# Giving each output store its own completion semaphore in a raw-Bass attention and MoE block kernel

A Trainium2 kernel in raw Bass, reviewed for correctness before it was run.

## The reference

~~~python
import numpy as np
import jax
import jax.numpy as jnp
def _softmax(x, axis=-1):
    return jax.nn.softmax(x, axis=axis)
def _gelu(x):
    return jax.nn.gelu(x, approximate=True)
def _silu(x):
    return jax.nn.silu(x)
def _sigmoid(x):
    return jax.nn.sigmoid(x)
def _layernorm(x, axis=-1, eps=1e-05):
    m = jnp.mean(x, axis=axis, keepdims=True)
    v = jnp.var(x, axis=axis, keepdims=True)
    return (x - m) / jnp.sqrt(v + eps)
def _scatter_add(tgt, idx, src, axis=0):
    return tgt.at[idx].add(src)
def _segment_sum(src, seg, n):
    return jax.ops.segment_sum(src, seg, n)
kernel_name = 'mk_sandwich_d1_jaxref_r8_6a6fe5'
def setup_inputs(seed: int=0):
    np.random.seed(seed)
    _w = jnp.asarray
    def _L0_attn_setup():
        import jax, jax.numpy as jnp
        import numpy as np
        import math
        H = 16
        SEG = 128
        DIL = 2
        def hilbert_perm(M: int) -> jnp.ndarray:
            g = int(math.ceil(math.sqrt(M)))
            grid = np.arange(g * g).reshape(g, g)
            grid[1::2] = grid[1::2, ::-1]
            flat = grid.reshape(-1)
            flat = flat[flat < M][:M]
            return jnp.asarray(flat, dtype=jnp.int32)
        key = jax.random.key(seed)
        kx, kq, ko = jax.random.split(key, 3)
        B, M, D = (4, 512, 128)
        x = jax.random.normal(kx, (B, M, D), dtype=jnp.float32)
        w_qkv = jax.random.normal(kq, (3 * D, D), dtype=jnp.float32) * D ** (-0.5)
        w_out = jax.random.normal(ko, (D, D), dtype=jnp.float32) * D ** (-0.5)
        return {'x': x, 'w_qkv': w_qkv, 'w_out': w_out}
    _L0_attn_in = _L0_attn_setup()
    def _L0_ffn_setup():
        import jax, jax.numpy as jnp
        import numpy as np
        D = 128
        F = 128
        E = 8
        K = 2
        B, T = (2, 256)
        def _moe_forward(x, router_w, w1, w2, shared_gate_up, shared_down, shared_gate_w):
            b, t, d = x.shape
            xf = x.reshape(-1, d)
            n = xf.shape[0]
            logits = xf @ router_w
            probs = jax.nn.softmax(logits, axis=-1)
            topw, topi = jax.lax.top_k(probs, K)
            combine = jnp.zeros((n, E), dtype=probs.dtype).at[jnp.arange(n)[:, None], topi].add(topw)
            h = jax.nn.silu(jnp.einsum('nd,edf->nef', xf, w1))
            ye = jnp.einsum('nef,efd->ned', h, w2)
            routed = jnp.einsum('ne,ned->nd', combine, ye)
            gu = xf @ shared_gate_up
            gate, up = (gu[:, :F], gu[:, F:])
            shared = jax.nn.silu(gate) * up @ shared_down
            shared = jax.nn.sigmoid(xf @ shared_gate_w) * shared
            return (routed + shared).reshape(b, t, d)
        key = jax.random.key(seed)
        ks = jax.random.split(key, 7)
        std = 0.02
        x = jax.random.normal(ks[0], (B, T, D), dtype=jnp.float32)
        router_w = jax.random.normal(ks[1], (D, E), dtype=jnp.float32) * std
        w1 = jax.random.normal(ks[2], (E, D, F), dtype=jnp.float32) * std
        w2 = jax.random.normal(ks[3], (E, F, D), dtype=jnp.float32) * std
        shared_gate_up = jax.random.normal(ks[4], (D, 2 * F), dtype=jnp.float32) * std
        shared_down = jax.random.normal(ks[5], (F, D), dtype=jnp.float32) * std
        shared_gate_w = jax.random.normal(ks[6], (D, 1), dtype=jnp.float32) * std
        return {'x': x, 'router_w': router_w, 'w1': w1, 'w2': w2, 'shared_gate_up': shared_gate_up, 'shared_down': shared_down, 'shared_gate_w': shared_gate_w}
    _L0_ffn_in = _L0_ffn_setup()
    _d = {'L0_attn_x': _L0_attn_in['x'], 'L0_attn_w_qkv': _L0_attn_in['w_qkv'], 'L0_attn_w_out': _L0_attn_in['w_out'], 'L0_ffn_router_w': _L0_ffn_in['router_w'], 'L0_ffn_w1': _L0_ffn_in['w1'], 'L0_ffn_w2': _L0_ffn_in['w2'], 'L0_ffn_shared_gate_up': _L0_ffn_in['shared_gate_up'], 'L0_ffn_shared_down': _L0_ffn_in['shared_down'], 'L0_ffn_shared_gate_w': _L0_ffn_in['shared_gate_w']}
    _x0 = _d['L0_attn_x']
    _d['L0_attn_x'] = jax.random.normal(jax.random.fold_in(jax.random.key(seed), 1), (4, 512, 128), dtype=_x0.dtype)
    del _x0
    return _d
def reference(L0_attn_x, L0_attn_w_qkv, L0_attn_w_out, L0_ffn_router_w, L0_ffn_w1, L0_ffn_w2, L0_ffn_shared_gate_up, L0_ffn_shared_down, L0_ffn_shared_gate_w):
    def _L0_attn_ref(x, w_qkv, w_out):
        import jax, jax.numpy as jnp
        import numpy as np
        import math
        H = 16
        SEG = 128
        DIL = 2
        def hilbert_perm(M: int) -> jnp.ndarray:
            g = int(math.ceil(math.sqrt(M)))
            grid = np.arange(g * g).reshape(g, g)
            grid[1::2] = grid[1::2, ::-1]
            flat = grid.reshape(-1)
            flat = flat[flat < M][:M]
            return jnp.asarray(flat, dtype=jnp.int32)
        B, M, Dm = x.shape
        hd = Dm // H
        scale = hd ** (-0.5)
        S = M // SEG
        qkv = x @ w_qkv.T
        qkv = qkv.reshape(B, M, 3, H, hd)
        q = qkv[:, :, 0].transpose(0, 2, 1, 3)
        k = qkv[:, :, 1].transpose(0, 2, 1, 3)
        v = qkv[:, :, 2].transpose(0, 2, 1, 3)
        perm = hilbert_perm(M)
        qh = q[:, :, perm]
        kh = k[:, :, perm]
        vh = v[:, :, perm]
        qh = qh.reshape(B, H, S, SEG, hd)
        kd = kh.reshape(B, H, S, SEG, hd)[:, :, :, ::DIL]
        vd = vh.reshape(B, H, S, SEG, hd)[:, :, :, ::DIL]
        scores = jnp.einsum('bhsqd,bhskd->bhsqk', qh * scale, kd)
        attn = jax.nn.softmax(scores, axis=-1)
        o = jnp.einsum('bhsqk,bhskd->bhsqd', attn, vd)
        o = o.reshape(B, H, M, hd).transpose(0, 2, 1, 3).reshape(B, M, Dm)
        return o @ w_out.T
    def _L0_ffn_ref(x, router_w, w1, w2, shared_gate_up, shared_down, shared_gate_w):
        import jax, jax.numpy as jnp
        import numpy as np
        D = 128
        F = 128
        E = 8
        K = 2
        B, T = (2, 256)
        def _moe_forward(x, router_w, w1, w2, shared_gate_up, shared_down, shared_gate_w):
            b, t, d = x.shape
            xf = x.reshape(-1, d)
            n = xf.shape[0]
            logits = xf @ router_w
            probs = jax.nn.softmax(logits, axis=-1)
            topw, topi = jax.lax.top_k(probs, K)
            combine = jnp.zeros((n, E), dtype=probs.dtype).at[jnp.arange(n)[:, None], topi].add(topw)
            h = jax.nn.silu(jnp.einsum('nd,edf->nef', xf, w1))
            ye = jnp.einsum('nef,efd->ned', h, w2)
            routed = jnp.einsum('ne,ned->nd', combine, ye)
            gu = xf @ shared_gate_up
            gate, up = (gu[:, :F], gu[:, F:])
            shared = jax.nn.silu(gate) * up @ shared_down
            shared = jax.nn.sigmoid(xf @ shared_gate_w) * shared
            return (routed + shared).reshape(b, t, d)
        return _moe_forward(x, router_w, w1, w2, shared_gate_up, shared_down, shared_gate_w)
    x = L0_attn_x
    x = x + _layernorm(_L0_attn_ref(_layernorm(x, axis=-1), L0_attn_w_qkv, L0_attn_w_out), axis=-1)
    x = x + _layernorm(_L0_ffn_ref(_layernorm(x, axis=-1), L0_ffn_router_w, L0_ffn_w1, L0_ffn_w2, L0_ffn_shared_gate_up, L0_ffn_shared_down, L0_ffn_shared_gate_w), axis=-1)
    return x
_drawn_inputs = setup_inputs
def setup_inputs(seed=0):
    import zlib
    import numpy as np
    out = dict(_drawn_inputs(seed))
    spreads = {}
    factors = {}
    for name, (base, spread) in spreads.items():
        noise = np.random.default_rng([zlib.crc32(name.encode()), seed]).standard_normal(out[name].shape)
        drawn = base * np.exp(spread * noise) if base else spread * noise
        out[name] = jnp.asarray(drawn.astype(out[name].dtype))
    for name, factor in factors.items():
        out[name] = (out[name] * factor).astype(out[name].dtype)
    return out
~~~

## The kernel before

This version failed with a semaphore race:

~~~text
SemaphoreRace: DVE (I-2903) waits for semaphore $108 stored >= 16, which can be met by SP (I-60) (incremented it to 16) and also by SP (I-62) (incremented it to 32): on hardware the wait may pass after either.
~~~

~~~python
from contextlib import ExitStack
import concourse.bass as bass
from concourse import mybir
F32 = mybir.dt.float32
F32R = mybir.dt.float32r
U32 = mybir.dt.uint32
ACT = mybir.ActivationFunctionType
ALU = mybir.AluOpType
AX = mybir.AxisListType
P = 128
B, T, D = 4, 512, 128
NT = T // P
H, HD = 16, 8
G = 4
HG = H // G
KEYS = 64
KB = NT * KEYS
SNAKE = 23
E = 8
RC = E + 2
VW = 2 * (HD + 1)
QSCALE = float(HD) ** -0.5
EPS = 1e-5
MROW = 96
C_ID, C_SEL = 0, P
C_HM = C_SEL + G * 8 * 32
C_ONE = C_HM + HG
C_VM = C_ONE + G * HG
C_VB = C_VM + 2
C_IO = C_VB + VW
C_END = C_IO + E
def snake_parts():
    rows = T // SNAKE
    return rows - rows % 2, rows * SNAKE
def sh_count(m):
    b, k = divmod(m, E + 2)
    return (E + 1) * b + (1 if k <= 1 else k)
def program(nc, x, w_qkv, w_out, router_w, w1, w2, gate_up, down, gate_w, consts, out):
    rows, tail = snake_parts()
    with ExitStack() as ctx:
        def sb(name, shape, dt=F32):
            return ctx.enter_context(nc.sbuf_tensor(name, shape, dt))
        def sem(name):
            return ctx.enter_context(nc.semaphore(name))
        cst = sb("cst", [P, C_END])
        sel = sb("sel", [P, G, 8, 32], F32R)
        X = sb("X", [P, B, NT, D])
        XN = sb("XN", [P, 2, NT, D])
        xTh = sb("xTh", [P, T], F32R)
        xTl = sb("xTl", [P, T], F32R)
        wqkv_n = sb("wqkv_n", [P, 3, D])
        wqkvh = sb("wqkvh", [P, 3, D], F32R)
        wqkvl = sb("wqkvl", [P, 3, D], F32R)
        wout_n = sb("wout_n", [P, D])
        woT = sb("woT", [P, D])
        qch = sb("qch", [P, T], F32R)
        qcl = sb("qcl", [P, T], F32R)
        kch = sb("kch", [P, KB], F32R)
        kcl = sb("kcl", [P, KB], F32R)
        xkh = sb("xkh", [P, NT, P], F32R)
        xkl = sb("xkl", [P, NT, P], F32R)
        Qs = sb("Qs", [P, 2, G, T], F32R)
        Ks = sb("Ks", [P, G, KB], F32R)
        Kb = sb("Kb", [P, 2, G, NT, HG, KEYS], F32R)
        Vb = sb("Vb", [P, 2, NT, 8, VW])
        negm = sb("negm", [P, 2, NT, H])
        Mq = sb("Mq", [P, 2, NT, P], F32R)
        Pr = sb("Pr", [P, 4, 4, P])
        rden = sb("rden", [P, 2, 2, 2 * H])
        O = sb("O", [P, 2, NT, D])
        oT = sb("oT", [P, T])
        TR = sb("TR", [P, B, NT, D])
        X3 = sb("X3", [P, NT, D])
        XH = sb("XH", [P, B, T], F32R)
        XL = sb("XL", [P, B, T], F32R)
        w1n = sb("w1n", [P, E, D])
        w1h = sb("w1h", [P, E, D], F32R)
        w1l = sb("w1l", [P, E, D], F32R)
        w2n = sb("w2n", [P, E, D])
        gun = sb("gun", [P, 2, D])
        guh = sb("guh", [P, 2, D], F32R)
        gul = sb("gul", [P, 2, D], F32R)
        dwn = sb("dwn", [P, D])
        rwn = sb("rwn", [P, RC])
        rwh = sb("rwh", [P, RC], F32R)
        rwl = sb("rwl", [P, RC], F32R)
        hs = sb("hs", [P, 4, T])
        acc = sb("acc", [P, B, NT, D])
        LG = sb("LG", [P, B, NT, RC])
        DL = sb("DL", [P, B, NT, E])
        EX = sb("EX", [P, B, NT, E])
        EZ = sb("EZ", [P, B, NT, 1])
        PB = sb("PB", [P, B, NT, E])
        M8 = sb("M8", [P, B, NT, 8])
        I8 = sb("I8", [P, B, NT, 8], U32)
        EQ = sb("EQ", [P, B, 2, NT, E])
        CW = sb("CW", [P, B, NT, E])
        nmx = sb("nmx", [P, B, 3, NT])
        SG = sb("SG", [P, B, NT])
        mh = sb("mh", [P, B, NT])
        FO = sb("FO", [P, 2, NT, D])
        ST = sb("ST", [P, 4, B, NT, 6])
        MV = sb("MV", [P, 4, B, NT, 2])
        LV = sb("LV", [P, 4, B, NT])
        Y0 = sb("Y0", [P, 4, B, NT])
        NA = sb("NA", [P, 4, B, 3, NT])
        RS = sb("RS", [P, 4, B, NT])
        NM = sb("NM", [P, 4, B, NT])
        nhalf = sb("nhalf", [P, NT])
        ps = [ctx.enter_context(nc.psum_tensor(f"bank{i}", [P, 512], F32)) for i in range(8)]
        S1, S2 = ps[0:2], ps[2:4]
        PA, PBk = ps[4], ps[5]
        PC, PD = ps[6], ps[7]
        names = ("ld_cst ld_wqkv ld_wout ld_w1 ld_w2 ld_gu ld_dwn ld_rw stored "
                 "selr kones vones mzero nhalf_set wT woT_ps wTh wTl woTr "
                 "w1hs w1ls guhs guls rwhs rwls rwz "
                 "xn xT_ps xh xl qc xk qh ql kc kh kl v_ps vb qs_ps qs ks_ps ks kb_d kb_p "
                 "s1 mx mq mT_ps mev s2 ex pv rd on oT_ps oTs y tr x3n x3T_ps x3h x3l rt lg "
                 "nx dl e8 ez sm rs8 pb m8 i8 eq eqs cw z1 sg "
                 "h sh hp ys ya f1 f2 mh_s step vs pw").split()
        S = {n: sem(n) for n in names}
        ld_x = [sem(f"ld_x{b}") for b in range(B)]
        st, ag, y0, rs, nm = ([sem(f"{n}{k}") for k in range(4)] for n in ("st", "ag", "y0_", "rs_", "nm_"))
        lv = [sem(f"lv{k}") for k in range(4)]
        ident = cst[:, C_ID:C_ID + P]
        x_v = x.rearrange("b (t p) d -> b p t d", p=P)
        out_v = out.rearrange("b (t p) d -> b p t d", p=P)
        def bank(t, n, w=P):
            return t[:, 0:n * w].rearrange("p (n w) -> p n w", n=n)
        def snake(src, dst):
            s = src[:, 0:rows * SNAKE].rearrange("p (r two c) -> p r two c", two=2, c=SNAKE)
            d = dst[:, 0:rows * SNAKE].rearrange("p (r two c) -> p r two c", two=2, c=SNAKE)
            return [(s[:, :, 0], d[:, :, 0]), (s[:, :, 1, ::-1], d[:, :, 1]), (src[:, tail:T], dst[:, tail:T])]
        block = ctx.enter_context(nc.Block())
        @block.sync
        def _(sp):
            sp.dma_start(cst[:], consts).then_inc(S["ld_cst"], 16)
            sp.dma_start(wqkv_n[:], w_qkv.rearrange("(c p) d -> p c d", p=P)).then_inc(S["ld_wqkv"], 16)
            for b in range(1, B):
                sp.dma_start(X[:, b], x_v[b]).then_inc(ld_x[b], 16)
            sp.dma_start(w1n[:], w1.rearrange("e d f -> d e f")).then_inc(S["ld_w1"], 16)
            sp.dma_start(w2n[:], w2.rearrange("e f d -> f e d")).then_inc(S["ld_w2"], 16)
            for b in range(B):
                sp.wait_ge(S["f2"], NT * (b + 1))
                sp.dma_start(out_v[b], FO[:, b % 2]).then_inc(S["stored"], 16)
            sp.wait_ge(S["stored"], 16 * B)
        @block.gpsimd
        def _(pool):
            nc.gpsimd.memset(nhalf[:], -0.5).then_inc(S["nhalf_set"], 1)
            nc.gpsimd.memset(rwn[:, E + 1:RC], 0.0).then_inc(S["rwz"], 1)
            nc.gpsimd.memset(Mq[:].bitcast(F32), 0.0).then_inc(S["mzero"], 1)
            def w_low(lo, full, hi, hs_, n, signal):
                pool.wait_ge(hs_, n)
                nc.gpsimd.tensor_tensor(lo, full, hi.bitcast(F32), ALU.subtract).then_inc(signal, 1)
            def k_blocks(b):
                pool.wait_ge(S["ld_cst"], 16)
                pool.wait_ge(S["ks"], 2 * b + 2)
                if b >= 2:
                    pool.wait_ge(S["s2"], 8 * (b - 1))
                shape = [MROW, NT, HG, KEYS]
                for g in (2, 3):
                    rows_ = Ks[0:MROW, g].bitcast(F32).rearrange("p (s k) -> p s k", s=NT)
                    nc.gpsimd.tensor_tensor(
                        Kb[0:MROW, b % 2, g], rows_.unsqueeze(2).to_broadcast(shape),
                        cst[0:MROW, C_HM:C_HM + HG].unsqueeze(1).unsqueeze(3).to_broadcast(shape),
                        ALU.mult).then_inc(S["kb_p"], 1)
            def key_columns(b):
                if b >= 1:
                    pool.wait_ge(S["v_ps"], b)
                for to, src, done in ((xkh, xTh, "xh"), (xkl, xTl, "xl")):
                    pool.wait_ge(S[done], 3 * (b + 1))
                    nc.gpsimd.tensor_copy(
                        to[:].rearrange("p s (two k) -> p s two k", two=2),
                        src[:, 0:T:2].rearrange("p (s k) -> p s k", s=NT).unsqueeze(2)
                        .to_broadcast([P, NT, 2, KEYS])).then_inc(S["xk"], 1)
            key_columns(0)
            k_blocks(0)
            w_low(rwl[:], rwn[:], rwh[:], S["rwhs"], 1, S["rwls"])
            key_columns(1)
            k_blocks(1)
            w_low(gul[:], gun[:], guh[:], S["guhs"], 1, S["guls"])
            w_low(w1l[:], w1n[:], w1h[:], S["w1hs"], 1, S["w1ls"])
            for b in range(2, B):
                key_columns(b)
                k_blocks(b)
            pool.wait_ge(S["nhalf_set"], 1)
            for b in range(B):
                pool.wait_ge(S["vs"], b + 1)
                nc.gpsimd.tensor_tensor(RS[:, 3, b], LV[:, 3, b], nhalf[:], ALU.pow).then_inc(S["pw"], 1)
        @block.tensor
        def _(pe):
            mm, tp = nc.tensor.matmul, nc.tensor.transpose
            def weights_T():
                pe.wait_ge(S["ld_cst"], 16)
                pe.wait_ge(S["ld_wqkv"], 16)
                for c in range(3):
                    i = tp(PA[:, c * P:(c + 1) * P], wqkv_n[:, c], ident)
                i.then_inc(S["wT"], 1)
                pe.wait_ge(S["ld_wout"], 16)
                tp(PBk[:, 0:P], wout_n[:], ident).then_inc(S["woT_ps"], 1)
            def x_T(b):
                pe.wait_ge(S["xn"], NT * (b + 1))
                if b == 0:
                    pe.wait_ge(S["wTh"], 1)
                    pe.wait_ge(S["wTl"], 1)
                else:
                    pe.wait_ge(S["ks"], 2 * b - 1)
                for t in range(NT):
                    i = tp(PA[:, t * P:(t + 1) * P], XN[:, b % 2, t], ident)
                i.then_inc(S["xT_ps"], 1)
            def split3(out_, wh, wl, vh, vl):
                mm(out_, wh, vh, start=True, stop=False)
                mm(out_, wl, vh, start=False, stop=False)
                return mm(out_, wh, vl, start=False, stop=True)
            def qkv(b):
                pe.wait_ge(S["xh"], 3 * (b + 1))
                pe.wait_ge(S["xl"], 3 * (b + 1))
                if b == 0:
                    pe.wait_ge(S["woTr"], 1)
                else:
                    pe.wait_ge(S["vb"], NT * b)
                split3(PBk[:], wqkvh[:, 0], wqkvl[:, 0], xTh[:], xTl[:]).then_inc(S["qc"], 1)
                split3(PA[:, 0:KB], wqkvh[:, 1], wqkvl[:, 1], xTh[:, 0:T:2], xTl[:, 0:T:2]).then_inc(S["kc"], 1)
            def values(b):
                pe.wait_ge(S["ks"], 2 * b + 2)
                pe.wait_ge(S["xk"], 2 * b + 2)
                for s in range(NT):
                    o = PBk[:, s * P:(s + 1) * P]
                    mm(o, xkh[:, s], wqkvh[:, 2], start=True, stop=False)
                    mm(o, xkh[:, s], wqkvl[:, 2], start=False, stop=False)
                    i = mm(o, xkl[:, s], wqkvh[:, 2], start=False, stop=True)
                i.then_inc(S["v_ps"], 1)
            def select(b):
                if b == 0:
                    pe.wait_ge(S["selr"], 1)
                pe.wait_ge(S["kh"], b + 1)
                pe.wait_ge(S["kl"], b + 1)
                pe.wait_ge(S["ql"], b + 1)
                for g in range(G):
                    if g == 1:
                        pe.wait_ge(S["qh"], b + 1)
                        pe.wait_ge(S["ql"], b + 1)
                    if g >= 2:
                        pe.wait_ge(S["qs"], G * b + g - 1)
                    o = (PA, PBk)[g % 2][0:MROW, :]
                    mm(o, sel[:, g, 0:3], qch[:], start=True, stop=False)
                    mm(o, sel[:, g, 2:5], qcl[:], start=False, stop=True).then_inc(S["qs_ps"], 1)
                for half in range(2):
                    pe.wait_ge(S["qs"], G * b + 3 + half)
                    for g in (0, 1):
                        o = (PA, PBk)[half][0:MROW, g * KB:(g + 1) * KB]
                        mm(o, sel[:, 2 * half + g, 4:7], kch[:], start=True, stop=False)
                        i = mm(o, sel[:, 2 * half + g, 5:8], kcl[:], start=False, stop=True)
                    i.then_inc(S["ks_ps"], 1)
            def scores_q(b, s):
                for half in range(2):
                    n = (b * NT + s) * 2 + half
                    if half == 0:
                        pe.wait_ge(S["qs"], G * (b + 1))
                        pe.wait_ge(S["kb_d"], HG * (b + 1))
                    else:
                        pe.wait_ge(S["kb_p"], 2 * (b + 1))
                    if n >= 2:
                        pe.wait_ge(S["mx"], n - 1)
                    for j in range(2):
                        g = 2 * half + j
                        i = mm(S1[n % 2][:, j * 256:(j + 1) * 256], Qs[0:MROW, b % 2, g, s * P:(s + 1) * P],
                               Kb[0:MROW, b % 2, g, s], start=True, stop=True)
                    i.then_inc(S["s1"], 1)
            def max_T(b):
                pe.wait_ge(S["mq"], 2 * (b + 1))
                if b == 1:
                    pe.wait_ge(S["on"], 2)
                if b >= 2:
                    pe.wait_ge(S["lg"], b - 1)
                for s in range(NT):
                    i = tp(PC[:, s * P:(s + 1) * P], Mq[:, b % 2, s].bitcast(F32), ident)
                i.then_inc(S["mT_ps"], 1)
            def scores_k(b, s):
                for half in range(2):
                    n = (b * NT + s) * 2 + half
                    pe.wait_ge(S["mev"], b + 1)
                    if b == 0 and s == 0 and half == 0:
                        pe.wait_ge(S["kones"], 2 * G)
                    if n >= 2:
                        pe.wait_ge(S["ex"], n - 1)
                    for j in range(4):
                        g, pr = 2 * half + j // 2, j % 2
                        i = mm(S2[n % 2][:, j * P:(j + 1) * P],
                               Kb[:, b % 2, g, s, 2 * pr:2 * pr + 2],
                               Qs[:, b % 2, g, s * P:(s + 1) * P], start=True, stop=True)
                    i.then_inc(S["s2"], 1)
            def attend(b, s):
                o = (PD, PC)[s // 2]
                if s == 0 and b >= 1:
                    pe.wait_ge(S["oTs"], b)
                if s == 2 and b >= 1:
                    pe.wait_ge(S["tr"], NT * b)
                if s == 2 and b == 0:
                    pe.wait_ge(S["mev"], 1)
                pe.wait_ge(S["vb"], NT * (b + 1))
                pe.wait_ge(S["vones"], 2)
                for half in range(2):
                    n = (b * NT + s) * 2 + half
                    pe.wait_ge(S["ex"], n + 1)
                    for j in range(4):
                        c = (s % 2) * 8 * VW + (half * 4 + j) * VW
                        i = mm(o[:, c:c + VW], Pr[:, n % 4, j], Vb[:, b % 2, s, half * 4 + j], start=True, stop=True)
                i.then_inc(S["pv"], 1)
            def project(b):
                pe.wait_ge(S["on"], 2 * (b + 1))
                if b >= 1:
                    pe.wait_ge(S["x3h"], b)
                    pe.wait_ge(S["x3l"], b)
                for s in range(NT):
                    i = tp(PD[:, s * P:(s + 1) * P], O[:, b % 2, s], ident)
                i.then_inc(S["oT_ps"], 1)
                pe.wait_ge(S["oTs"], b + 1)
                pe.wait_ge(S["mev"], min(b + 2, B))
                if b == B - 1:
                    pe.wait_ge(S["lg"], B - 1)
                for s in range(NT):
                    i = mm(PC[:, s * P:(s + 1) * P], oT[:, s * P:(s + 1) * P], woT[:], start=True, stop=True)
                i.then_inc(S["y"], 1)
            def moe_in(b):
                pe.wait_ge(S["x3n"], NT * (b + 1))
                if b + 1 < B:
                    pe.wait_ge(S["on"], 2 * (b + 1) + 1)
                for s in range(NT):
                    i = tp(PD[:, s * P:(s + 1) * P], X3[:, s], ident)
                i.then_inc(S["x3T_ps"], 1)
            def router(b):
                pe.wait_ge(S["x3h"], b + 1)
                pe.wait_ge(S["x3l"], b + 1)
                pe.wait_ge(S["rwhs"], 1)
                pe.wait_ge(S["rwls"], 1)
                if b + 1 < B:
                    pe.wait_ge(S["on"], 2 * (b + 2))
                for s in range(NT):
                    xh, xl = XH[:, b, s * P:(s + 1) * P], XL[:, b, s * P:(s + 1) * P]
                    o = PC[:, s * RC:(s + 1) * RC]
                    mm(o, xh, rwh[:], start=True, stop=False)
                    mm(o, xh, rwl[:], start=False, stop=False)
                    i = mm(o, xl, rwh[:], start=False, stop=True)
                i.then_inc(S["rt"], 1)
            weights_T()
            x_T(0)
            qkv(0)
            select(0)
            values(0)
            for s in range(NT):
                scores_q(0, s)
            for i in range(B + 1):
                if i + 1 < B:
                    x_T(i + 1)
                    if i < B:
                        max_T(i)
                    qkv(i + 1)
                elif i < B:
                    max_T(i)
                if i >= 1:
                    project(i - 1)
                if i + 1 < B:
                    select(i + 1)
                    values(i + 1)
                if i < B:
                    for s in range(NT):
                        scores_k(i, s)
                        if i + 1 < B:
                            scores_q(i + 1, s)
                        if s >= 1:
                            attend(i, s - 1)
                    attend(i, NT - 1)
                if i >= 1:
                    moe_in(i - 1)
                    router(i - 1)
            def hidden(n, wh, wl, b):
                pe_bank = ps[n % 4]
                if n >= 4:
                    m = n - 4
                    pe.wait_ge(S["sh"], sh_count(m))
                    if m % (E + 2) == 1:
                        pe.wait_ge(S["hp"], m // (E + 2) + 1)
                split3(pe_bank[:], wh, wl, XH[:, b], XL[:, b]).then_inc(S["h"], 1)
            def outputs(n, lhs, w):
                pe_bank = ps[4 + n % 4]
                if n >= 4:
                    pe.wait_ge(S["ya"], NT * (n - 3))
                for s in range(NT):
                    i = mm(pe_bank[:, s * P:(s + 1) * P], lhs[:, s * P:(s + 1) * P], w, start=True, stop=True)
                i.then_inc(S["ys"], 1)
            pe.wait_ge(S["mx"], 8 * B)
            pe.wait_ge(S["ex"], 8 * B)
            pe.wait_ge(S["ks"], 2 * B)
            pe.wait_ge(S["lg"], B)
            for n_, k in (("w1hs", 1), ("w1ls", 1), ("guhs", 1), ("guls", 1)):
                pe.wait_ge(S[n_], k)
            pe.wait_ge(S["ld_w2"], 16)
            pe.wait_ge(S["ld_dwn"], 16)
            for b in range(B):
                n0, m0 = (E + 2) * b, (E + 1) * b
                hidden(n0, guh[:, 0], gul[:, 0], b)
                hidden(n0 + 1, guh[:, 1], gul[:, 1], b)
                hidden(n0 + 2, w1h[:, 0], w1l[:, 0], b)
                for e in range(-1, E):
                    if 0 <= e + 1 < E and e >= 0:
                        hidden(n0 + 3 + e, w1h[:, e + 1], w1l[:, e + 1], b)
                    if e < 0:
                        pe.wait_ge(S["hp"], b + 1)
                        outputs(m0, hs[:, 3], dwn[:])
                    else:
                        pe.wait_ge(S["sh"], (E + 1) * b + e + 2)
                        outputs(m0 + 1 + e, hs[:, e % 3], w2n[:, e])
        @block.scalar
        def _(act):
            A = nc.scalar.activation
            act.dma_start(X[:, 0], x_v[0]).then_inc(ld_x[0], 16)
            act.dma_start(wout_n[:], w_out).then_inc(S["ld_wout"], 16)
            act.dma_start(gun[:], gate_up.rearrange("d (c f) -> d c f", c=2)).then_inc(S["ld_gu"], 16)
            act.dma_start(dwn[:], down).then_inc(S["ld_dwn"], 16)
            act.dma_start(rwn[:, 0:E], router_w).then_inc(S["ld_rw"], 16)
            act.dma_start(rwn[:, E:E + 1], gate_w).then_inc(S["ld_rw"], 16)
            def ln_seed(k, b):
                act.wait_ge(ag[k], NT * (b + 1))
                A(LV[:, k, b], NA[:, k, b, 0], ACT.Ln).then_inc(lv[k], 1)
                act.wait_ge(lv[k], b + 1)
                A(Y0[:, k, b], LV[:, k, b], ACT.Exp, scale=-0.5).then_inc(y0[k], 1)
            def normalise_x(b):
                act.wait_ge(nm[0], b + 1)
                act.wait_ge(ld_x[b], 16)
                if b >= 2:
                    act.wait_ge(S["xT_ps"], b - 1)
                for t in range(NT):
                    A(XN[:, b % 2, t], X[:, b, t], ACT.Identity, scale=RS[:, 0, b, t:t + 1],
                      bias=NM[:, 0, b, t:t + 1]).then_inc(S["xn"], 1)
            def x_high(b):
                act.wait_ge(S["xT_ps"], b + 1)
                if b >= 1:
                    act.wait_ge(S["kc"], b)
                    act.wait_ge(S["xk"], 2 * b)
                for s_, d_ in snake(PA, xTh):
                    A(d_, s_, ACT.Copy).then_inc(S["xh"], 1)
            def max_rows(b):
                act.wait_ge(S["mT_ps"], b + 1)
                src = PC[MROW:P, 0:T].unsqueeze(1).to_broadcast([P - MROW, G, T])
                if b >= 2:
                    act.wait_ge(S["s2"], 8 * (b - 1))
                A(Qs[MROW:P, b % 2], src, ACT.Copy).then_inc(S["mev"], 1)
            def qk_high(b):
                act.wait_ge(S["qc"], b + 1)
                if b >= 1:
                    act.wait_ge(S["qs_ps"], G * b)
                A(qch[:], PBk[:], ACT.Copy, scale=QSCALE).then_inc(S["qh"], 1)
                act.wait_ge(S["kc"], b + 1)
                if b >= 1:
                    act.wait_ge(S["ks_ps"], 2 * b)
                A(kch[:], PA[:, 0:KB], ACT.Copy).then_inc(S["kh"], 1)
            def o_copy(b):
                act.wait_ge(S["oT_ps"], b + 1)
                if b >= 1:
                    act.wait_ge(S["y"], b)
                A(oT[:], PD[:], ACT.Copy).then_inc(S["oTs"], 1)
            def qk_rows(b):
                if b >= 2:
                    act.wait_ge(S["s2"], 8 * (b - 1))
                for g in range(G):
                    act.wait_ge(S["qs_ps"], G * b + g + 1)
                    A(Qs[0:MROW, b % 2, g], (PA, PBk)[g % 2][0:MROW, :], ACT.Copy).then_inc(S["qs"], 1)
                for half in range(2):
                    act.wait_ge(S["ks_ps"], 2 * b + half + 1)
                    if b >= 1:
                        act.wait_ge(*((S["kb_d"], HG * b) if half == 0 else (S["kb_p"], 2 * b)))
                    A(Ks[0:MROW, 2 * half:2 * half + 2], (PA, PBk)[half][0:MROW, :].rearrange(
                        "p (g n) -> p g n", g=2), ACT.Copy).then_inc(S["ks"], 1)
            def exps(b, s):
                for half in range(2):
                    n = (b * NT + s) * 2 + half
                    act.wait_ge(S["s2"], n + 1)
                    if n >= 4:
                        act.wait_ge(S["pv"], (n - 4) // 2 + 1)
                    A(Pr[:, n % 4], bank(S2[n % 2], 4), ACT.Exp).then_inc(S["ex"], 1)
            def normalise_3(b):
                act.wait_ge(nm[2], b + 1)
                if b >= 1:
                    act.wait_ge(S["x3T_ps"], b)
                for t in range(NT):
                    A(X3[:, t], TR[:, b, t], ACT.Identity, scale=RS[:, 2, b, t:t + 1],
                      bias=NM[:, 2, b, t:t + 1]).then_inc(S["x3n"], 1)
            def x3_high(b):
                act.wait_ge(S["x3T_ps"], b + 1)
                A(XH[:, b], PD[:], ACT.Copy).then_inc(S["x3h"], 1)
            def router_exp(b):
                act.wait_ge(S["dl"], b + 1)
                A(EX[:, b], DL[:, b], ACT.Exp).then_inc(S["e8"], 1)
                A(EZ[:, b], LG[:, b, :, E:E + 1], ACT.Exp, scale=-1.0).then_inc(S["ez"], 1)
            act.wait_ge(S["wT"], 1)
            A(wqkvh[:], bank(PA, 3), ACT.Copy).then_inc(S["wTh"], 1)
            act.wait_ge(S["woT_ps"], 1)
            A(woT[:], PBk[:, 0:P], ACT.Copy).then_inc(S["woTr"], 1)
            act.wait_ge(S["ld_cst"], 16)
            for u in range(2):
                for g in range(G):
                    A(Kb[MROW:P, u, g], cst[MROW:P, C_ONE + g * HG:C_ONE + (g + 1) * HG].unsqueeze(1).unsqueeze(3)
                      .to_broadcast([P - MROW, NT, HG, KEYS]), ACT.Copy).then_inc(S["kones"], 1)
            ln_seed(0, 0)
            normalise_x(0)
            x_high(0)
            qk_high(0)
            qk_rows(0)
            act.wait_ge(S["ld_rw"], 32)
            act.wait_ge(S["rwz"], 1)
            A(rwh[:], rwn[:], ACT.Copy).then_inc(S["rwhs"], 1)
            act.wait_ge(S["ld_gu"], 16)
            A(guh[:], gun[:], ACT.Copy).then_inc(S["guhs"], 1)
            act.wait_ge(S["ld_w1"], 16)
            A(w1h[:], w1n[:], ACT.Copy).then_inc(S["w1hs"], 1)
            ln_seed(0, 1)
            normalise_x(1)
            for i in range(B + 1):
                if i + 1 < B:
                    x_high(i + 1)
                if i < B:
                    max_rows(i)
                if i + 1 < B:
                    qk_high(i + 1)
                if i >= 1:
                    o_copy(i - 1)
                if i + 1 < B:
                    qk_rows(i + 1)
                if i >= 1:
                    ln_seed(1, i - 1)
                if i < B:
                    exps(i, 0)
                    exps(i, 1)
                if i >= 1:
                    ln_seed(2, i - 1)
                    normalise_3(i - 1)
                if i < B:
                    exps(i, 2)
                    exps(i, 3)
                if i + 2 < B:
                    ln_seed(0, i + 2)
                    normalise_x(i + 2)
                if i >= 1:
                    x3_high(i - 1)
                    router_exp(i - 1)
            for b in range(B):
                for k in range(-1, E):
                    n = (E + 2) * b + (0 if k < 0 else k + 2)
                    act.wait_ge(S["h"], n + 1)
                    if k < 0:
                        if b >= 1:
                            act.wait_ge(S["ys"], (E + 1) * (b - 1) + 1)
                        A(hs[:, 3], ps[n % 4][:], ACT.Silu).then_inc(S["sh"], 1)
                    else:
                        if k >= 3:
                            act.wait_ge(S["ys"], (E + 1) * b + k - 1)
                        elif b >= 1:
                            last = max(e for e in range(E) if e % 3 == k)
                            act.wait_ge(S["ys"], (E + 1) * (b - 1) + last + 2)
                        A(hs[:, k % 3], ps[n % 4][:], ACT.Silu).then_inc(S["sh"], 1)
        @block.vector
        def _(dve):
            V = nc.vector
            steps = [0]
            def link(ins):
                steps[0] += 1
                ins.then_inc(S["step"], 1)
                dve.wait_ge(S["step"], steps[0])
            def stats(k, b, tiles):
                for t in range(NT):
                    V.bn_stats(ST[:, k, b, t], tiles[t]).then_inc(st[k], 1)
                for t in range(NT):
                    dve.wait_ge(st[k], NT * b + t + 1)
                    i = V.bn_aggr(MV[:, k, b, t], ST[:, k, b, t])
                    if t < NT - 1:
                        i.then_inc(ag[k], 1)
                    else:
                        link(i)
                V.tensor_scalar(NA[:, k, b, 0], MV[:, k, b, :, 1], EPS, None, ALU.add).then_inc(ag[k], 1)
            def refine(k, b):
                dve.wait_ge(y0[k], b + 1)
                link(V.tensor_tensor(NA[:, k, b, 1], NA[:, k, b, 0], Y0[:, k, b], ALU.mult))
                link(V.tensor_tensor(NA[:, k, b, 2], NA[:, k, b, 1], Y0[:, k, b], ALU.mult))
                link(V.tensor_scalar(NA[:, k, b, 1], NA[:, k, b, 2], -0.5, 1.5, ALU.mult, ALU.add))
                V.tensor_tensor(RS[:, k, b], NA[:, k, b, 1], Y0[:, k, b], ALU.mult).then_inc(rs[k], 1)
                dve.wait_ge(rs[k], b + 1)
                V.scalar_tensor_tensor(out=NM[:, k, b], in0=MV[:, k, b, :, 0], scalar=-1.0, in1=RS[:, k, b],
                                       op0=ALU.mult, op1=ALU.mult).then_inc(nm[k], 1)
            def stats_x(b):
                dve.wait_ge(ld_x[b], 16)
                stats(0, b, [X[:, b, t] for t in range(NT)])
                refine(0, b)
            def x_low(b):
                dve.wait_ge(S["xh"], 3 * (b + 1))
                if b >= 1:
                    dve.wait_ge(S["kc"], b)
                    dve.wait_ge(S["xk"], 2 * b)
                for (s_, d_), (_, h_) in zip(snake(PA, xTl), snake(PA, xTh)):
                    V.tensor_tensor(d_, s_, h_.bitcast(F32), ALU.subtract).then_inc(S["xl"], 1)
            def qk_low(b):
                dve.wait_ge(S["qh"], b + 1)
                V.scalar_tensor_tensor(out=qcl[:], in0=PBk[:], scalar=QSCALE, in1=qch[:].bitcast(F32),
                                       op0=ALU.mult, op1=ALU.subtract).then_inc(S["ql"], 1)
                dve.wait_ge(S["kh"], b + 1)
                V.tensor_tensor(kcl[:], PA[:, 0:KB], kch[:].bitcast(F32), ALU.subtract).then_inc(S["kl"], 1)
            def v_blocks(b):
                dve.wait_ge(S["v_ps"], b + 1)
                if b >= 2:
                    dve.wait_ge(S["pv"], NT * (b - 1))
                m = cst[:, C_VM:C_VM + 2].unsqueeze(1).unsqueeze(3).to_broadcast([P, 8, 2, HD])
                for s in range(NT):
                    o = Vb[:, b % 2, s].rearrange("p j (two c) -> p j two c", two=2)[:, :, :, 0:HD]
                    v = PBk[:, s * P:(s + 1) * P].rearrange("p (j two c) -> p j two c", two=2, c=HD)
                    V.tensor_tensor(o, v, m, ALU.mult).then_inc(S["vb"], 1)
            def k_blocks(b):
                dve.wait_ge(S["ks"], 2 * b + 1)
                if b >= 2:
                    dve.wait_ge(S["s2"], 8 * (b - 1))
                for h in range(HG):
                    V.tensor_scalar(Kb[0:MROW, b % 2, 0:2, :, h].rearrange("p g s k -> p (g s) k"),
                                    Ks[0:MROW, 0:2].bitcast(F32).rearrange("p g (s k) -> p (g s) k", k=KEYS),
                                    cst[0:MROW, C_HM + h:C_HM + h + 1], None, ALU.mult).then_inc(S["kb_d"], 1)
            def maxima(b, s):
                for half in range(2):
                    n = (b * NT + s) * 2 + half
                    dve.wait_ge(S["s1"], n + 1)
                    V.tensor_reduce(negm[:, b % 2, s, 8 * half:8 * half + 8], bank(S1[n % 2], 8, KEYS), AX.X,
                                    ALU.max, negate=True).then_inc(S["mx"], 1)
            def max_split(b):
                dve.wait_ge(S["mx"], 8 * (b + 1))
                if b == 0:
                    dve.wait_ge(S["mzero"], 1)
                V.tensor_copy(Mq[:, b % 2, :, MROW:MROW + H], negm[:, b % 2]).then_inc(S["mq"], 1)
                dve.wait_ge(S["mq"], 2 * b + 1)
                V.tensor_tensor(Mq[:, b % 2, :, MROW + H:P], negm[:, b % 2],
                                Mq[:, b % 2, :, MROW:MROW + H].bitcast(F32), ALU.subtract).then_inc(S["mq"], 1)
            def divide(b, c):
                dve.wait_ge(S["pv"], NT * b + 2 * c + 2)
                o = (PD, PC)[c][:, 0:2 * 8 * VW].rearrange("p (n w) -> p n w", w=HD + 1)
                V.reciprocal(rden[:, b % 2, c], o[:, :, HD]).then_inc(S["rd"], 1)
                dve.wait_ge(S["rd"], 2 * b + c + 1)
                V.tensor_tensor(O[:, b % 2, 2 * c:2 * c + 2].rearrange("p s (h d) -> p (s h) d", d=HD), o[:, :, 0:HD],
                                rden[:, b % 2, c].unsqueeze(2).to_broadcast([P, 2 * H, HD]),
                                ALU.mult).then_inc(S["on"], 1)
            def residual(b):
                dve.wait_ge(S["y"], b + 1)
                stats(1, b, [PC[:, t * P:(t + 1) * P] for t in range(NT)])
            def residual2(b):
                refine(1, b)
                for t in range(NT):
                    V.scalar_tensor_tensor(out=TR[:, b, t], in0=PC[:, t * P:(t + 1) * P], scalar=RS[:, 1, b, t:t + 1],
                                           in1=X[:, b, t], op0=ALU.mult, op1=ALU.add).then_inc(S["tr"], 1)
                dve.wait_ge(S["tr"], NT * (b + 1))
                stats(2, b, [TR[:, b, t] for t in range(NT)])
            def x3_low(b):
                dve.wait_ge(S["x3h"], b + 1)
                V.tensor_tensor(XL[:, b], PD[:], XH[:, b].bitcast(F32), ALU.subtract).then_inc(S["x3l"], 1)
            def route(b):
                dve.wait_ge(S["rt"], b + 1)
                V.tensor_copy(LG[:, b], bank(PC, NT, RC)).then_inc(S["lg"], 1)
                dve.wait_ge(S["lg"], b + 1)
                V.tensor_reduce(nmx[:, b, 0], LG[:, b, :, 0:E], AX.X, ALU.max, negate=True).then_inc(S["nx"], 1)
                dve.wait_ge(S["nx"], b + 1)
                V.tensor_tensor(DL[:, b], LG[:, b, :, 0:E], nmx[:, b, 0].unsqueeze(2).to_broadcast([P, NT, E]),
                                ALU.add).then_inc(S["dl"], 1)
            def route2(b):
                def wide(a):
                    return a.unsqueeze(2).to_broadcast([P, NT, E])
                dve.wait_ge(S["ez"], b + 1)
                V.tensor_reduce(nmx[:, b, 1], EX[:, b], AX.X, ALU.add).then_inc(S["sm"], 1)
                link(V.tensor_scalar(EZ[:, b], EZ[:, b], 1.0, None, ALU.add))
                V.reciprocal(SG[:, b], EZ[:, b, :, 0]).then_inc(S["sg"], 1)
                link(V.reciprocal(nmx[:, b, 2], nmx[:, b, 1]))
                V.tensor_tensor(PB[:, b], EX[:, b], wide(nmx[:, b, 2]), ALU.mult).then_inc(S["pb"], 1)
                dve.wait_ge(S["pb"], b + 1)
                for t in range(NT):
                    V.max(M8[:, b, t], PB[:, b, t]).then_inc(S["m8"], 1)
                for t in range(NT):
                    dve.wait_ge(S["m8"], NT * b + t + 1)
                    V.max_index(I8[:, b, t], M8[:, b, t], PB[:, b, t]).then_inc(S["i8"], 1)
                dve.wait_ge(S["i8"], NT * (b + 1))
                iota = cst[:, C_IO:C_IO + E].unsqueeze(1).to_broadcast([P, NT, E])
                for j in range(2):
                    V.tensor_tensor(EQ[:, b, j], iota, wide(I8[:, b, :, j]), ALU.is_equal).then_inc(S["eq"], 1)
                dve.wait_ge(S["eq"], 2 * (b + 1))
                link(V.tensor_tensor(EQ[:, b, 0], EQ[:, b, 0], EQ[:, b, 1], ALU.add))
                V.tensor_tensor(CW[:, b], EQ[:, b, 0], PB[:, b], ALU.mult).then_inc(S["cw"], 1)
            dve.wait_ge(S["ld_cst"], 16)
            stats_x(0)
            dve.wait_ge(S["wTh"], 1)
            V.tensor_tensor(wqkvl[:], bank(PA, 3), wqkvh[:].bitcast(F32), ALU.subtract).then_inc(S["wTl"], 1)
            V.tensor_copy(sel[:].rearrange("p g b c -> p (g b c)"), cst[:, C_SEL:C_HM]).then_inc(S["selr"], 1)
            for u in range(2):
                V.tensor_copy(Vb[:, u].rearrange("p s j c -> p (s j) c"),
                              cst[:, C_VB:C_VB + VW].unsqueeze(1).to_broadcast([P, NT * 8, VW])).then_inc(S["vones"], 1)
            dve.wait_ge(S["vones"], 2)
            x_low(0)
            qk_low(0)
            stats_x(1)
            k_blocks(0)
            v_blocks(0)
            for s in range(NT):
                maxima(0, s)
            max_split(0)
            for i in range(B + 1):
                if i + 1 < B:
                    x_low(i + 1)
                    qk_low(i + 1)
                if i >= 1:
                    residual(i - 1)
                if i + 1 < B:
                    k_blocks(i + 1)
                    v_blocks(i + 1)
                    maxima(i + 1, 0)
                if i >= 1:
                    residual2(i - 1)
                if i + 1 < B:
                    maxima(i + 1, 1)
                if i >= 1:
                    refine(2, i - 1)
                if i < B:
                    divide(i, 0)
                if i + 1 < B:
                    maxima(i + 1, 2)
                    maxima(i + 1, 3)
                    max_split(i + 1)
                if i + 2 < B:
                    stats_x(i + 2)
                if i < B:
                    divide(i, 1)
                if i >= 1:
                    x3_low(i - 1)
                    route(i - 1)
                    route2(i - 1)
            def accumulate(b, k):
                n = (E + 1) * b + k + 1
                dve.wait_ge(S["ys"], n + 1)
                if k < 0:
                    dve.wait_ge(S["sg"], b + 1)
                if k == 0:
                    dve.wait_ge(S["cw"], b + 1)
                for t in range(NT):
                    y = ps[4 + n % 4][:, t * P:(t + 1) * P]
                    if k < 0:
                        V.tensor_scalar(acc[:, b, t], y, SG[:, b, t:t + 1], None, ALU.mult).then_inc(S["ya"], 1)
                    else:
                        dve.wait_ge(S["ya"], NT * (n - 1) + t + 1)
                        V.scalar_tensor_tensor(out=acc[:, b, t], in0=y, scalar=CW[:, b, t, k:k + 1],
                                               in1=acc[:, b, t], op0=ALU.mult, op1=ALU.add).then_inc(S["ya"], 1)
            def norm_out(b):
                dve.wait_ge(S["ya"], NT * (E + 1) * (b + 1))
                for t in range(NT):
                    V.bn_stats(ST[:, 3, b, t], acc[:, b, t]).then_inc(st[3], 1)
                for t in range(NT):
                    dve.wait_ge(st[3], NT * b + t + 1)
                    V.bn_aggr(MV[:, 3, b, t], ST[:, 3, b, t]).then_inc(ag[3], 1)
                dve.wait_ge(ag[3], NT * (b + 1))
                V.tensor_scalar(LV[:, 3, b], MV[:, 3, b, :, 1], EPS, None, ALU.add).then_inc(S["vs"], 1)
            def finish(b):
                dve.wait_ge(S["pw"], b + 1)
                V.tensor_tensor(mh[:, b], MV[:, 3, b, :, 0], RS[:, 3, b], ALU.mult).then_inc(S["mh_s"], 1)
                if b >= 2:
                    dve.wait_ge(S["stored"], 16 * (b - 1))
                for t in range(NT):
                    V.scalar_tensor_tensor(out=acc[:, b, t], in0=acc[:, b, t], scalar=RS[:, 3, b, t:t + 1],
                                           in1=TR[:, b, t], op0=ALU.mult, op1=ALU.add).then_inc(S["f1"], 1)
                dve.wait_ge(S["mh_s"], b + 1)
                link(V.tensor_tensor(mh[:, b], NM[:, 1, b], mh[:, b], ALU.subtract))
                for t in range(NT):
                    dve.wait_ge(S["f1"], NT * b + t + 1)
                    V.tensor_scalar(FO[:, b % 2, t], acc[:, b, t], mh[:, b, t:t + 1], None,
                                    ALU.add).then_inc(S["f2"], 1)
            for b in range(B):
                n = (E + 2) * b + 1
                dve.wait_ge(S["h"], n + 1)
                dve.wait_ge(S["sh"], (E + 1) * b + 1)
                V.tensor_tensor(hs[:, 3], ps[n % 4][:], hs[:, 3], ALU.mult).then_inc(S["hp"], 1)
                accumulate(b, -1)
                accumulate(b, 0)
                if b >= 1:
                    finish(b - 1)
                for k in range(1, E):
                    accumulate(b, k)
                norm_out(b)
            finish(B - 1)
def constants():
    import numpy as np
    c = np.zeros((P, C_END), np.float32)
    eye = np.eye(P, dtype=np.float32)
    c[:, C_ID:C_ID + P] = eye
    for g in range(G):
        for j in (0, 1, 4, 6):
            at = C_SEL + (g * 8 + j) * 32
            c[:, at:at + 32] = eye[:, 32 * g:32 * g + 32]
    p = np.arange(P)
    for h in range(HG):
        c[:MROW, C_HM + h] = (p[:MROW] % 32) // HD == h
    for h in range(H):
        c[MROW:, C_ONE + h] = (p[MROW:] - MROW) % H == h
    for j in range(2):
        half = (p // KEYS == j).astype(np.float32)
        c[:, C_VM + j] = half
        c[:, C_VB + j * (HD + 1) + HD] = half
    c[:, C_IO:C_IO + E] = np.arange(E)
    return c
_INS = ["L0_attn_x", "L0_attn_w_qkv", "L0_attn_w_out", "L0_ffn_router_w", "L0_ffn_w1", "L0_ffn_w2",
        "L0_ffn_shared_gate_up", "L0_ffn_shared_down", "L0_ffn_shared_gate_w"]
def kernel(**inputs):
    import numpy as np
    import concourse.bacc as bacc
    from concourse.bass_utils import run_bass_kernel_spmd as run
    nc = bacc.Bacc("TRN2", target_bir_lowering=False, num_devices=1)
    arrays, args = {}, []
    named = [(n, np.ascontiguousarray(inputs[n])) for n in _INS] + [("consts", constants())]
    for n, a in named:
        arrays[f"in_{n}"] = a
        args.append(nc.dram_tensor(f"in_{n}", a.shape, mybir.dt.from_np(a.dtype), kind="ExternalInput").ap())
    out = nc.dram_tensor("out", (B, T, D), F32, kind="ExternalOutput").ap()
    program(nc, *args, out)
    r = run(nc, [arrays], core_ids=[0])
    return r.results[0]["out"]
~~~

## The change

The kernel runs a whole layer on one NeuronCore: LayerNorm, segmented dilated attention with a snake permutation, LayerNorm plus residual, then a top-2 MoE with a shared expert, LayerNorm and a second residual. Outputs are staged in the two-deep buffer `FO` and stored by SP, one DMA per batch. The change replaces the single counter `stored` with a list of four semaphores. The reuse wait in `finish` and the final waits on SP each then name the one store they depend on.

~~~diff
--- before.py
+++ after.py
@@ -110,9 +110,9 @@
         ps = [ctx.enter_context(nc.psum_tensor(f"bank{i}", [P, 512], F32)) for i in range(8)]
         S1, S2 = ps[0:2], ps[2:4]
         PA, PBk = ps[4], ps[5]
         PC, PD = ps[6], ps[7]
-        names = ("ld_cst ld_wqkv ld_wout ld_w1 ld_w2 ld_gu ld_dwn ld_rw stored "
+        names = ("ld_cst ld_wqkv ld_wout ld_w1 ld_w2 ld_gu ld_dwn ld_rw "
                  "selr kones vones mzero nhalf_set wT woT_ps wTh wTl woTr "
                  "w1hs w1ls guhs guls rwhs rwls rwz "
                  "xn xT_ps xh xl qc xk qh ql kc kh kl v_ps vb qs_ps qs ks_ps ks kb_d kb_p "
                  "s1 mx mq mT_ps mev s2 ex pv rd on oT_ps oTs y tr x3n x3T_ps x3h x3l rt lg "
@@ -120,8 +120,9 @@
                  "h sh hp ys ya f1 f2 mh_s step vs pw").split()
         S = {n: sem(n) for n in names}
         ld_x = [sem(f"ld_x{b}") for b in range(B)]
         st, ag, y0, rs, nm = ([sem(f"{n}{k}") for k in range(4)] for n in ("st", "ag", "y0_", "rs_", "nm_"))
+        stored = [sem(f"stored{b}") for b in range(B)]
         lv = [sem(f"lv{k}") for k in range(4)]
         ident = cst[:, C_ID:C_ID + P]
         x_v = x.rearrange("b (t p) d -> b p t d", p=P)
         out_v = out.rearrange("b (t p) d -> b p t d", p=P)
@@ -141,10 +142,11 @@
             sp.dma_start(w1n[:], w1.rearrange("e d f -> d e f")).then_inc(S["ld_w1"], 16)
             sp.dma_start(w2n[:], w2.rearrange("e f d -> f e d")).then_inc(S["ld_w2"], 16)
             for b in range(B):
                 sp.wait_ge(S["f2"], NT * (b + 1))
-                sp.dma_start(out_v[b], FO[:, b % 2]).then_inc(S["stored"], 16)
-            sp.wait_ge(S["stored"], 16 * B)
+                sp.dma_start(out_v[b], FO[:, b % 2]).then_inc(stored[b], 16)
+            for b in range(B):
+                sp.wait_ge(stored[b], 16)
         @block.gpsimd
         def _(pool):
             nc.gpsimd.memset(nhalf[:], -0.5).then_inc(S["nhalf_set"], 1)
             nc.gpsimd.memset(rwn[:, E + 1:RC], 0.0).then_inc(S["rwz"], 1)
@@ -760,9 +762,9 @@
             def finish(b):
                 dve.wait_ge(S["pw"], b + 1)
                 V.tensor_tensor(mh[:, b], MV[:, 3, b, :, 0], RS[:, 3, b], ALU.mult).then_inc(S["mh_s"], 1)
                 if b >= 2:
-                    dve.wait_ge(S["stored"], 16 * (b - 1))
+                    dve.wait_ge(stored[b - 2], 16)
                 for t in range(NT):
                     V.scalar_tensor_tensor(out=acc[:, b, t], in0=acc[:, b, t], scalar=RS[:, 3, b, t:t + 1],
                                            in1=TR[:, b, t], op0=ALU.mult, op1=ALU.add).then_inc(S["f1"], 1)
                 dve.wait_ge(S["mh_s"], b + 1)
~~~

## The check

The check is the build for the chip, then a run in the instruction-level simulator with its race detector on. The run must end, and the outputs must be finite and agree with the reference within bounds. The ways it can end:

A. it passes
B. a data race: two accesses to the same memory (SBUF, PSUM or DRAM) that nothing orders, a PSUM bank conflict among them
C. a semaphore race: a wait that different increments can meet, or an increment or clear that is not ordered with a wait and can change what the wait sees
D. deadlock or hang: instructions wait on each other for ever, whether the build finds the cycle, the simulator stops, or the run times out
E. NaN or inf turns up in an output or on the way
F. wrong values: finite, but they differ from the reference by more than the check allows
G. a read of memory that was never written or still holds another tile's data, or an access out of bounds
H. the build refuses the kernel: no space, an operand or instruction that the hardware rules do not allow, or a check of the builder such as low-precision accumulation
I. the chip stops the program with an error

## The review, before the run

**The changed handshake.** Each `stored[b]` gets exactly one increment, `sp.dma_start(out_v[b], FO[:, b % 2]).then_inc(stored[b], 16)`. The value 16 can therefore only mean that store b has fully landed. The old counter let the engine increments of store 1 help fill the 16 meant for store 0. The Trainium skill's DMA page describes this and recommends one semaphore per transfer in flight.

**Reuse of `FO`.** `finish(2)` overwrites slot 0, last read by store 0, after `dve.wait_ge(stored[b - 2], 16)`, which is `stored[0]`. `finish(3)` overwrites slot 1 after `stored[1]`. The wait precedes the `FO` writes in DVE program order. Batches 0 and 1 use fresh slots and need no wait.

**FO into the store.** SP waits `S["f2"] >= NT * (b + 1)`, and DVE alone increments `f2`, four times per batch. The totals 4, 8, 12 and 16 match.

**End of program.** SP waits for 16 on all four semaphores, so no store is outstanding. No use of `S["stored"]` remains after the name was removed.

**Semaphore supply.** There are 89 names, 4 `ld_x`, 20 in the five lists, 4 `stored` and 4 `lv`. That makes 121, up from 118. The earlier report put `stored`, ninth in the list, at $108. An upward allocation then ends near 220, below 256.

**Other DMA semaphores.** `ld_rw` is raised by two DMAs, but its only wait is for 32, which needs both. Every other load semaphore has one DMA.

**Deadlock in the tail.**
- `finish(2)` sits between `accumulate(3, 0)` and `accumulate(3, 1)`. It needs `pw >= 3`, which follows `vs` from `norm_out(2)`, and it needs store 0, which SP issues after `f2 >= 4`.
- Neither depends on later DVE work. PE stalls on `ya` only until DVE resumes.
- `finish(3)` needs `pw >= 4` and store 1, both reachable.

**MoE counts.** `sh_count` gives 9b+1 for the gate and up slots and 9b+k for an expert. This matches nine Silu increments per batch, and the up bank adds `hp`. `ya` rises by 36 per batch, and `norm_out` waits `NT * (E + 1) * (b + 1)`.

**Same-engine order in `finish`.** `mh_s`, `f1` and `link` cover the reads of `mh` and `acc`. `NM[:, 1, b]` is covered by the later wait on `tr`, because DVE finishes in order. Batches 2 and 3 repeat the pattern of batches 0 and 1.

**Layout.**
- T = 512 gives 22 full rows of 23 and a tail at 506, matching `hilbert_perm`. The reference leaves the output permuted, and so does the kernel.
- The selector blocks yield Q rows [qh, qh, ql] and K rows [kh, kl, kh]. Rows 96–127 add the negated maximum as high and low parts.
- Value columns are pair*18 + two*9 + c with the denominator at c = 8, which `divide` reads.

**PSUM groups.** Each accumulation group is closed before the next starts in the same bank. Clearing on `start=True` loses no partial sum.

**Numerics.**
- QKV, the router and the hidden matmuls use three-term splits. Second FFN matmuls, `attend` and `project` are plain fp32.
- The FFN output is small, so its variance is near EPS and the last LayerNorm amplifies error. With fp32-level inputs, that still leaves small errors.
- `TR` omits the mean term of the norm on the attention output. LayerNorm ignores that shift, and `finish` restores it through `NM[:, 1, b] - mh`.

**Least trusted place.** The earlier failure concerned a wait in `finish(2)`, so it gives no evidence that final values had been compared. Routing near ties and the amplified last norm are the remaining exposure, but the formulas match the reference.

Chances: A 87%, B 2%, C 3%, D 1%, E 1%, F 4%, G 0.5%, H 1%, I 0.5%.

Forecast: A

## The result

The version passed the check.

## Why

**What the earlier run decides.** The report on the version before names one wait: DVE "waits for semaphore $108 stored >= 16, which can be met by SP (I-60) (incremented it to 16) and also by SP (I-62) (incremented it to 32)". Each store added 16 to one counter, so 16 is the total after store 0 and 32 the total after store 1. The wait for 16 is the one in `finish(2)`, since `16 * (b - 1)` is 16 at b = 2.

The order of the stores on SP does not repair that. The Trainium skill's page "DMA: Bandwidth & Descriptors" states that a DMA's engines finish independently, so a later transfer's early increments can complete an earlier transfer's count. Twelve from store 0 and four from store 1 would make 16 while four engines of store 0 had not finished and could still be reading `FO[:, 0]`.

**Why the new form holds.** `sp.dma_start(out_v[b], FO[:, b % 2]).then_inc(stored[b], 16)` raises each semaphore once. A value of 16 then has a single meaning. The check accepts this version, and the printed change touches nothing but this handshake.

**Index of the reuse wait.** `dve.wait_ge(stored[b - 2], 16)` names the last reader of the slot about to be rewritten.
- `finish(2)` writes slot 0 after store 0.
- `finish(3)` writes slot 1 after store 1.

Two slips lie close by (both not run):
- With `stored[b - 1]`, `finish(2)` would wait for store 1, not for store 0, whose slot it rewrites.
- With `stored[b]`, the kernel would hang. In DVE order the wait comes before the `f2` increments of `finish(b)`. In SP order `sp.wait_ge(S["f2"], NT * (b + 1))` comes before store b. DVE would wait for SP, and SP for DVE.

**From DVE to SP.** Each `finish` gives `f2` four increments from one engine, and SP waits for 4, 8, 12 and 16. SP also waits for 16 on all four semaphores before it ends, so the last two stores are covered as well.

**Other buffers that are used again.**
- `Pr` slot n % 4: `act.wait_ge(S["pv"], (n - 4) // 2 + 1)` covers the segment that read it for n - 4, since `pv` rises once per two values of n.
- `Kb` and `Vb` at b >= 2: `s2 >= 8 * (b - 1)` and `pv >= NT * (b - 1)` are the totals at the end of batch b - 2.
- `hs[:, k % 3]`: for k >= 3 the last reader is output 9b + k - 2 counted from zero, so the wait for `ys` at 9b + k - 1 is exact.
- The banks in the expert phase: PE first waits for `mx` and `ex` at 8 * B, `ks` at 2 * B and `lg` at B. The waits on `vb` in `attend(3, ...)` and on `x3l` in `router(3)` cover the last DVE readers of `PBk` and `PD`.

**Load semaphores.** `ld_rw` is raised by two DMAs, but its only wait is for 32, which needs both. A wait for 16 there would be the same kind of ambiguity (not run).

**What is not settled.** No error size is printed, so the numerical margin is unknown. No run leaves out the split matmuls or the `refine` steps (which serve the first three norms, not the last), so how much each contributes is not known. It is also not shown whether the earlier version would have given right values.

## On a chip

The Trainium skill's page "ScalarE: Activation LUTs" says that `Exp`, `Ln` and `Silu` are table approximations with per-function error budgets, 400 ULP for `exp`. How the F32R matmul splits round on the chip rests on nothing shown, and no chip run or timing is shown.

## The review in hindsight

The forecast was right. The deciding step was "Each `stored[b]` gets exactly one increment", followed by matching `stored[b - 2]` to slots 0 and 1. The first removes the ambiguity that the tool had reported, and the second shows that the right store is awaited. Checking `ld_rw` for the same pattern was also worthwhile, because it is the only semaphore left that two DMAs raise.

There is one real gap. The review gives B only 2%, but it never traces the reuse of `Pr`, `Kb`, `Vb` or `hs`, nor the handover of the eight banks from attention to the expert phase. Its PSUM paragraph treats accumulation groups and not engines that share a bank. Those counts can be closed from the code, and they hold, but the review did not show it.

The caution that the earlier failure gave no evidence of compared values was sound: the printed report names a semaphore race and nothing about the outputs.

## What to carry to other kernels

When several DMAs that can be in flight together raise one semaphore, a wait for a partial total does not say which transfer has landed. Give each such transfer its own semaphore, or wait only for the total of all of them. After splitting a counter, check three things: one increment for each semaphore, an index that names the last reader of the slot being reused, and a final wait on every one.
